# Pre-norm gated state-space layer, then a top-1 routed expert layer

A Trainium2 kernel in raw Bass, and a series of changes to it. Each change is traced through the code, then its result is given.

Tokens are taken in blocks of 512, as four tiles of 128. For each block PE transposes the normalised rows and multiplies by split high and low weights, ACT and DVE copy and split the results, and a doubling scan over `SA` carries the state from block to block. The tail of a block (second normalisation, expert choice, row positions) runs one block later, and Pool scatters the finished rows to per-expert lists in `routed`. After the last block the expert weights are transposed through the five banks of `EBANKS`, the list ends are padded, and slots of 128 rows are loaded, multiplied and stored. Every engine follows its own program, and counting semaphores order all accesses across engines.

## The inputs

The reference program's inputs, by name, type and shape:

~~~text
L0_attn_x: float32 [2, 4096, 512]
L0_attn_A: float32 [128, 128]
L0_attn_B_w: float32 [128, 512]
L0_attn_B_b: float32 [128]
L0_attn_C_w: float32 [512, 128]
L0_attn_C_b: float32 [512]
L0_attn_D_w: float32 [512, 512]
L0_attn_D_b: float32 [512]
L0_attn_s_w1: float32 [256, 512]
L0_attn_s_b1: float32 [256]
L0_attn_s_w2: float32 [128, 256]
L0_attn_s_b2: float32 [128]
L0_attn_g_w: float32 [512, 512]
L0_attn_g_b: float32 [512]
L0_ffn_gate_w: float32 [8, 512]
L0_ffn_expert_w: float32 [8, 512, 512]
~~~

## The kernel

This version passes the check below. Parts that the changes do not touch are left out, as marked.

~~~python
import concourse.bass as bass
from concourse import mybir
from contextlib import ExitStack
def preln_ssm_moe_kernel(nc, x, A, B_w, B_b, C_w, C_b, D_w, D_b, s_w1, s_b1, s_w2, s_b2, g_w, g_b,
                         gate_w, expert_w, out):
    f32, f32r, bf16, i32 = mybir.dt.float32, mybir.dt.float32r, mybir.dt.bfloat16, mybir.dt.int32
    ALU, ACT, AX = mybir.AluOpType, mybir.ActivationFunctionType, mybir.AxisListType
    P = 128
    NB, S, D = x.shape
    NS = A.shape[0]
    DH = s_w1.shape[0]
    E = expert_w.shape[0]
    KD, KH = D // P, DH // P
    EPS = 1e-5
    TB = 512
    SB = TB // NB
    NT = TB // P
    NBLK = NB * S // TB
    LASTB = NBLK - 1
    J = 4
    CH = SB // J
    CW = CH * NB
    EC = (CH + 1) * NB
    KIN = J.bit_length() - 1
    LEVELS = [2 ** i for i in range(CH.bit_length())]
    NSTEP = 1 + KIN + len(LEVELS)
    POWERS = list(range(1, J + 1)) + [J * o for o in LEVELS[1:]]
    RW = D + 4
    MEAN, RSTD, TID = D, D + 1, D + 2
    REG = NB * S + P
    DUMMY = E * REG
    SLOTS = NB * S // P + E - 1
    OOB = NB * S
    RING = 3
    M = 4
    FULL = SLOTS // M
    SC_RANK, SC_COUNT, SC_TURN = 2 * NT * E, 4 * NT * E, 2 * P
    x_t = [x[n].rearrange("(b t p) d -> b p t d", t=SB // P, p=P) for n in range(NB)]
    out_rows = out.rearrange("n s d -> (n s) d")
    routed = nc.dram_tensor("routed_rows", (DUMMY + P, RW), f32, kind="Internal").ap()
    def wait(eng, sem, value):
        if not isinstance(value, int) or value > 0:
            eng.wait_ge(sem, value)
    with ExitStack() as keep:
        def psum(name):
            return keep.enter_context(nc.psum_tensor(name, [P, 512], f32))
        def sem(name):
            return keep.enter_context(nc.semaphore(name))
        def kb(name, shape, dt=f32):
            return keep.enter_context(nc.sbuf_tensor(name, shape, dt))
        Y = [psum(f"y{i}") for i in range(NT)]
        G, TP, SA, SC = psum("gates"), psum("turned"), psum("scan"), psum("scores")
        XT_BANKS = [SA, TP, SC, G]
        raw = kb("raw_weights", [P, RING, KD, D])
        ident = kb("ident", [P, P])
        tri, ones = kb("strictly_before", [P, P], bf16), kb("ones", [P, P], bf16)
        run = kb("list_ends", [P, E])
        e_iota = kb("expert_iota", [P, NT, E])
        end_rows = kb("list_end_rows", [1, E], i32)
# ... lines 60 to 89 left out
        with ExitStack() as main:
            def sb(name, shape, dt=f32):
                return main.enter_context(nc.sbuf_tensor(name, shape, dt))
            def pair(name, shape):
                return sb(name + "_hi", shape, f32r), sb(name + "_lo", shape, f32r)
# ... lines 95 to 97 left out
            AT = pair("A_powers", [P, len(POWERS), NS])
# ... lines 99 to 109 left out
        with ExitStack() as later:
            We = [later.enter_context(nc.sbuf_tensor("expert" + h, [P, E, KD, D], f32r)) for h in ("_hi", "_lo")]
# ... lines 112 to 115 left out
        S_ = {}
# ... lines 117 to 133 left out
        def counted_waits(eng, *waits):
            waits = [(sem, v if isinstance(v, int) else eng.to_reg(v)) for sem, v in waits]
            eng.wait_ge(S_["ident_made"], 1)
            for sem, v in waits:
                wait(eng, sem, v)
        def by_block(bank):
            return bank[:].rearrange("p (k t) -> p k t", k=KD)
        def token_order(t):
            return t[:].rearrange("p (n c j) -> p j c n", n=NB, j=J)
        JOBS = []
# ... lines 144 to 157 left out
        RAW_NEED = [48, 16, 16]
        PREP_BANKS = Y + [G, TP, SA]
        def job_view(j):
            _, _, n, dst = JOBS[j]
            bank = PREP_BANKS[j % len(PREP_BANKS)][:, 0:n]
            return bank.rearrange("p (k e) -> p k e", e=E) if len(dst[0].shape) == 3 else bank
        PK = [1] + [2 ** i for i in range(1, POWERS[-1].bit_length() - 1)]
        def tslot(k):
            i = POWERS.index(k)
            return powT[:, i * NS:(i + 1) * NS]
        def pslot(k):
            i = PK.index(k)
            return raw_A if k == 1 else powP[:, i * NS:(i + 1) * NS]
        ROUNDS = [[("T", 1, 0, 0)], [("T", 2, 1, 1), ("P", 2, 1, 1)],
# ... lines 172 to 174 left out
        PREP = []
        for n in range(max(len(JOBS), len(ROUNDS))):
            PREP += [("job", n)] * (n < len(JOBS)) + [("pow", n)] * (n < len(ROUNDS))
        EBANKS = [G] + Y
        NE = E * KD
        NEB = len(EBANKS)
        E_STEPS = [5, 8, 10, 15]
        def by_pool(n):
            return n < KD or n % 3 == 0
        def pool_count(n):
            return sum(map(by_pool, range(n)))
        def dve_count(n):
            return n - pool_count(n)
        def turn_bank(b, i):
            return SA if isinstance(b, int) and b == LASTB and i % 2 else TP
        block = keep.enter_context(nc.Block())
        @block.sync
        def _(sp):
            def load_x(b):
                wait(sp, S_["xn_ready"], NT * b)
                for n in range(NB):
                    sp.dma_start(xin[:, 2 * n:2 * n + 2, :], x_t[n][b] if isinstance(b, int)
                                 else x_t[n][bass.ds(b, 1)].rearrange("o p t d -> p (o t) d")
                                 ).then_inc(S_["xin_loaded"], 16)
            def load_residual(b, q, turn):
                wait(sp, rows_sent[q], 16 * NT * turn)
                for n in range(NB):
                    sp.dma_start(xrow[q][:, 2 * n:2 * n + 2, 0:D], x_t[n][b] if isinstance(b, int)
                                 else x_t[n][bass.ds(b, 1)].rearrange("o p t d -> p (o t) d")
                                 ).then_inc(xres_loaded[q], 16)
            def load_expert(e):
                sp.dma_start(raw[:, e % RING], expert_w[e].rearrange("(f p) d -> p f d", p=P)
                             ).then_inc(raw_loaded[e % RING], 16)
            sp.dma_start(raw[:, 0, 0:KH], s_w1.rearrange("(f p) d -> p f d", p=P)).then_inc(raw_loaded[0], 16)
            sp.dma_start(raw[:, 0, 2], B_w).then_inc(raw_loaded[0], 16)
            sp.dma_start(raw[:, 0, 3, 0:DH], s_w2).then_inc(raw_loaded[0], 16)
            load_x(0)
            sp.dma_start(raw[:, 1], D_w.rearrange("(f p) d -> p f d", p=P)).then_inc(raw_loaded[1], 16)
            sp.dma_start(raw[:, 2], g_w.rearrange("(f p) d -> p f d", p=P)).then_inc(raw_loaded[2], 16)
            load_residual(0, 0, 0)
            load_x(1)
            load_residual(1, 1, 0)
            load_x(2)
            sp.wait_ge(S_["pad_made"], 1)
            sp.dma_start(routed[DUMMY:DUMMY + P, :], padrow[:]).then_inc(S_["pad_sent"], 16)
            sp.wait_ge(S_["w_turned"], len(JOBS))
            for e in range(RING):
                load_expert(e)
            with sp.Fori(1, NBLK // 2 - 1) as t:
                load_x(t * 2 + 1)
                load_residual(t * 2, 0, t)
                load_x(t * 2 + 2)
                load_residual(t * 2 + 1, 1, t)
            load_x(LASTB)
            load_residual(LASTB - 1, 0, NBLK // 2 - 1)
            load_residual(LASTB, 1, NBLK // 2 - 1)
            def load_experts(first, end):
                for e in range(first, end):
                    sp.wait_ge(S_["expert_turned"], KD * (e - RING + 1))
                    load_expert(e)
            load_experts(RING, RING + E_STEPS[3] // KD)
            sp.wait_ge(S_["ends_ready"], 1)
            for e in range(E):
                end = sp.value_load(end_rows[0:1, e:e + 1], min_val=0, max_val=DUMMY - P)
                sp.dma_start(routed[bass.ds(end, P), :], padrow[:]).then_inc(S_["pad_sent"], 16)
            load_experts(RING + E_STEPS[3] // KD, E)
            for q in range(2):
                sp.wait_ge(rows_sent[q], 16 * NT * NBLK // 2)
            sp.wait_ge(S_["pad_sent"], 16 * (E + 1))
            sp.wait_ge(S_["row_table"], 1)
            def load_slot(s, m):
                row = sp.value_load(slot_row[0:1, bass.ds(s, 1)], min_val=0, max_val=DUMMY)
                wait(sp, S_["slot_result"], s - M + 1)
                wait(sp, S_["slot_ids"], s - M + 1)
                sp.dma_start(rows[m], routed[bass.ds(row, P), :]).then_inc(row_loaded[m], 16)
            for m in range(M):
                load_slot(m, m)
# ... lines 252 to 257 left out
        def _(pool):
# ... lines 259 to 292 left out
            def rstd2(b, q):
                row_i = xrow[q][:].bitcast(i32)[:, :, TID]
                counted_waits(pool, (S_["mv2_ready"], b + 1))
                nc.gpsimd.tensor_scalar(ve2[:], mv2[:, :, 1], EPS, None, ALU.add).then_inc(S_["ve2_ready"], 1)
                nc.gpsimd.tensor_copy(xrow[q][:, :, MEAN], mv2[:, :, 0]).then_inc(S_["mean_copied"], 1)
                pool.wait_ge(S_["ve2_ready"], b + 1)
                nc.gpsimd.tensor_tensor(xrow[q][:, :, RSTD], ve2[:], mhalf[:], ALU.pow).then_inc(S_["rstd2_ready"], 1)
                counted_waits(pool, (S_["ids_ready"], b + 2))
                nc.gpsimd.tensor_scalar(row_i, row_i, float(2 * SB), None, ALU.add).then_inc(S_["ids_ready"], 1)
            def scatter(b, q):
                counted_waits(pool, (S_["dest_ready"], b + 1), (S_["rstd2_ready"], b + 1),
                              (S_["mean_copied"], b + 1), (S_["ids_ready"], b + 3))
                for i in range(NT):
                    nc.gpsimd.indirect_dma_start(
                        out=routed, out_offset=bass.IndirectOffsetOnAxis(ap=dest[q][:, i:i + 1], axis=0),
                        in_=xrow[q][:, i, :], in_offset=None).then_inc(rows_sent[q], 16)
# ... lines 309 to 318 left out
            def body(b, q, turn):
                if not (isinstance(b, int) and b == 0):
                    residual(b - 1, 1 - q)
                    rstd2(b - 1, 1 - q)
                if not (isinstance(b, int) and b == LASTB):
                    rstd1(b + 1)
                if not (isinstance(b, int) and b < 2):
                    scatter(b - 2, q)
                for i in range(NT):
                    bias(b, q, turn, i)
# ... lines 329 to 336 left out
            scatter(LASTB - 1, 0)
            def experts(first, end):
                for n in filter(by_pool, range(first, end)):
                    pool.wait_ge(S_["expert_hi"], n + 1)
                    pool.wait_ge(S_["expert_full"], pool_count(n) + 1)
                    hi, lo = We[0][:, n // KD, n % KD, :], We[1][:, n // KD, n % KD, :]
                    nc.gpsimd.tensor_tensor(lo, lo.bitcast(f32), hi.bitcast(f32), ALU.subtract
                                            ).then_inc(S_["expert_lo_pool"], 1)
            experts(0, E_STEPS[0])
            rstd2(LASTB, 1)
            experts(E_STEPS[0], E_STEPS[-1])
            scatter(LASTB, 1)
            experts(E_STEPS[-1], NE)
            def slot_base(s, m, turn):
                counted_waits(pool, (row_loaded[m], 16 * (turn + 1)), (out_sent[m], 16 * turn))
                nc.gpsimd.tensor_copy(ids[m][:], rows[m].bitcast(i32)[:, TID:TID + 1]).then_inc(S_["slot_ids"], 1)
                pool.wait_ge(S_["slot_norm"], s + 1)
                nc.gpsimd.tensor_tensor(rows[m][:, 0:D], rows[m][:, 0:D], rnorm[m], ALU.add
                                        ).then_inc(S_["slot_base"], 1)
            def slot_store(s, m):
                counted_waits(pool, (S_["slot_result"], s + 1), (S_["slot_ids"], s + 1))
                nc.gpsimd.indirect_dma_start(
                    out=out_rows, out_offset=bass.IndirectOffsetOnAxis(ap=ids[m][:, 0:1], axis=0),
                    in_=res[m], in_offset=None, bounds_check=OOB - 1, oob_is_err=False
                ).then_inc(out_sent[m], 16)
            def slot(s, m, turn):
                slot_base(s, m, turn)
                if not (isinstance(s, int) and s == 0):
                    slot_store(s - 1, (m - 1) % M)
# ... lines 366 to 376 left out
        def _(act):
# ... lines 378 to 389 left out
            for what, n in PREP:
# ... lines 391 to 396 left out
                else:
                    act.wait_ge(S_["w_turned"], n + 1)
                    nc.scalar.activation(JOBS[n][3][0], job_view(n), ACT.Copy).then_inc(S_["w_hi"], 1)
            act.wait_ge(S_["pow_copied"], copied)
            nc.scalar.activation(AT[0][:].rearrange("p k s -> p (k s)"), powT[:, 0:len(POWERS) * NS],
                                 ACT.Copy).then_inc(S_["pow_hi"], 1)
            act.wait_ge(S_["cols_loaded"], 16 * (KH + 2))
            def tail_hi(b, i):
                act.wait_ge(S_["x2T_psum"], NT * b + i + 1)
                nc.scalar.activation(x2T[0][:, :, i % 2 * P:(i % 2 + 1) * P], by_block(turn_bank(b, i)), ACT.Copy
                                     ).then_inc(S_["x2T_hi"], 1)
            def scoresT(b, pair):
                act.wait_ge(S_["scoresT_psum"], 2 * b + pair + 1)
                nc.scalar.activation(scT[:], SC[0:2 * E, SC_TURN:], ACT.Copy).then_inc(S_["scoresT_ready"], 1)
            def gates(b, i):
                act.wait_ge(S_["g_sum"], NT * b + i + 1)
                nc.scalar.activation(gate[:, i, :], gate[:, i, :], ACT.Sigmoid).then_inc(S_["gate_ready"], 1)
            def body(b):
                tail = not (isinstance(b, int) and b == 0)
                for i in range(NT):
                    act.wait_ge(S_["xT_psum"], NT * b + i + 1)
                    nc.scalar.activation(xT[0][:, :, i * P:(i + 1) * P], by_block(XT_BANKS[i]), ACT.Copy
                                         ).then_inc(S_["xT_hi"], 1)
                for m in range(KH):
                    act.wait_ge(S_["s1_psum"], KH * b + m + 1)
                    wait(act, S_["silu_lo"], KH * (b - 1) + m + 1)
                    nc.scalar.activation(silu[:, m, :], (TP, G)[m][:], ACT.Sigmoid, bias=b1[:, m:m + 1]
                                         ).then_inc(S_["s1_sig"], 1)
                    act.wait_ge(S_["silu_ready"], KH * b + m + 1)
                    nc.scalar.activation(sT[0][:, m, :], silu[:, m, :], ACT.Copy).then_inc(S_["silu_hi"], 1)
                act.wait_ge(S_["s2_psum"], b + 1)
                nc.scalar.activation(sel[:], SC[:], ACT.Sigmoid, bias=b2[:]).then_inc(S_["sel_ready"], 1)
                if tail:
                    tail_hi(b - 1, 0)
                    tail_hi(b - 1, 1)
                    scoresT(b - 1, 0)
                    tail_hi(b - 1, 2)
                gates(b, 0)
                if tail:
                    tail_hi(b - 1, 3)
                    scoresT(b - 1, 1)
                gates(b, 1)
                act.wait_ge(S_["h_sum"], b + 1)
                nc.scalar.activation(token_order(hT[0]), z[:], ACT.Copy).then_inc(S_["h_hi"], 1)
                gates(b, 2)
                gates(b, 3)
            body(0)
            body(1)
            with act.Fori(2, NBLK) as b:
                body(b)
            def experts(first, end):
                for n in range(first, end):
                    act.wait_ge(S_["expert_turned"], n + 1)
                    nc.scalar.activation(We[0][:, n // KD, n % KD, :], EBANKS[n % NEB][:], ACT.Copy
                                         ).then_inc(S_["expert_hi"], 1)
                    if by_pool(n):
                        nc.scalar.activation(We[1][:, n // KD, n % KD, :].bitcast(f32), EBANKS[n % NEB][:], ACT.Copy
                                             ).then_inc(S_["expert_full"], 1)
            experts(0, E_STEPS[0])
            for pair in range(2):
                tail_hi(LASTB, 2 * pair)
                tail_hi(LASTB, 2 * pair + 1)
                experts(E_STEPS[pair], E_STEPS[pair + 1])
                scoresT(LASTB, pair)
            experts(E_STEPS[2], NE)
            def slot_hi(s, q):
                act.wait_ge(S_["slot_turned"], s + 1)
                wait(act, S_["slot_psum"], s - 1)
                nc.scalar.activation(x2T[0][:, :, q * P:(q + 1) * P], by_block((TP, SC)[q]), ACT.Copy).then_inc(S_["slot_hi"], 1)
            for s in range(M):
                slot_hi(s, s % 2)
# ... lines 468 to 473 left out
        def _(dve):
            def ln1_stats(b, i):
                if i == 0:
                    dve.wait_ge(S_["xin_loaded"], 16 * NB * (b + 1))
                nc.vector.bn_stats(st1[:, i, :], xin[:, i, :]).then_inc(S_["stats1"], 1)
            def ln1_mv(b):
                counted_waits(dve, (S_["stats1"], NT * (b + 1)), (S_["rstd1_ready"], b))
                for i in range(NT):
                    ins = nc.vector.bn_aggr(mv1[:, i, :], st1[:, i, :])
                ins.then_inc(S_["mv1_ready"], 1)
            def normalise1(b, first=0, end=NT):
                dve.wait_ge(S_["rstd1_ready"], b + 1)
                dve.wait_ge(S_["mv1_ready"], b + 1)
                wait(dve, S_["xT_psum"], NT * b)
                for i in range(first, end):
                    nc.vector.tensor_scalar(xn[:, i, :], xin[:, i, :], mv1[:, i, 0:1], rs1[:, i:i + 1],
                                            ALU.subtract, ALU.mult).then_inc(S_["xn_ready"], 1)
# ... lines 491 to 504 left out
            def split(hi, lo, src, n):
                dve.wait_ge(S_["scan_sum"], n)
                nc.vector.tensor_copy(hi, src).then_inc(S_["scan_hi"], 1)
                dve.wait_ge(S_["scan_hi"], n)
                nc.vector.tensor_tensor(lo, src, hi.bitcast(f32), ALU.subtract).then_inc(S_["scan_lo"], 1)
            def inside(b, k):
                n = NSTEP * b + 2 + k
                o = 2 ** k * CW
                dve.wait_ge(S_["scan_psum"], (NSTEP - 1) * b + k + 1)
                nc.vector.tensor_tensor(z2[:, o:], SA[:, o:], z2[:, o:], ALU.add).then_inc(S_["scan_sum"], 1)
                if k < KIN - 1:
                    split(zp[0][:, o:], zp[1][:, o:], z2[:, o:], n)
                else:
                    split(endp[0][:, NB:], endp[1][:, NB:], z2[:, (J - 1) * CW:], n)
                    nc.vector.tensor_copy(ends[:, NB:], z2[:, (J - 1) * CW:]).then_inc(S_["carry_ready"], 1)
            def over(b, l):
                n = NSTEP * b + 2 + KIN + l
                o = LEVELS[l] * NB
                dve.wait_ge(S_["scan_psum"], (NSTEP - 1) * b + KIN + l + 1)
                if l == 0:
                    dve.wait_ge(S_["carry_ready"], 3 * b + 1)
                nc.vector.tensor_tensor(ends[:, o:], SA[:, o:EC], ends[:, o:], ALU.add).then_inc(S_["scan_sum"], 1)
                split(endp[0][:, o:], endp[1][:, o:], ends[:, o:], n)
            def gate_sum(b, i):
                dve.wait_ge(S_["g_psum"], NT * b + i + 1)
                wait(dve, S_["x1_ready"], NT * (b - 1) + i + 1)
                nc.vector.tensor_tensor(gate[:, i, :], G[:], bias_g[:], ALU.add).then_inc(S_["g_sum"], 1)
            def gated(b):
                for i in range(NT):
                    dve.wait_ge(S_["y_psum"], NT * b + i + 1)
                    dve.wait_ge(S_["bias_gated"], NT * b + i + 1)
                    nc.vector.tensor_tensor(gate[:, i, :], Y[i][:], gate[:, i, :], ALU.mult
                                            ).then_inc(S_["yg_ready"], 1)
            def ln2_stats(b, q, i):
                dve.wait_ge(S_["x1_ready"], NT * b + i + 1)
                nc.vector.bn_stats(st2[:, i, :], xrow[q][:, i, 0:D]).then_inc(S_["stats2"], 1)
            def ln2_mv(b):
                counted_waits(dve, (S_["stats2"], NT * (b + 1)), (S_["rstd2_ready"], b), (S_["mean_copied"], b))
                for i in range(NT):
                    ins = nc.vector.bn_aggr(mv2[:, i, :], st2[:, i, :])
                ins.then_inc(S_["mv2_ready"], 1)
            def normalise2(b, q, first=0, end=NT):
                dve.wait_ge(S_["rstd2_ready"], b + 1)
                dve.wait_ge(S_["mean_copied"], b + 1)
                wait(dve, S_["x2T_psum"], NT * b)
                for i in range(first, end):
                    nc.vector.tensor_scalar(xn2[:, i, :], xrow[q][:, i, 0:D], xrow[q][:, i, MEAN:MEAN + 1],
                                            xrow[q][:, i, RSTD:RSTD + 1], ALU.subtract, ALU.mult
                                            ).then_inc(S_["xn2_ready"], 1)
            def tail_lo(b, i):
                dve.wait_ge(S_["x2T_hi"], NT * b + i + 1)
                hi, lo = [h[:, :, i % 2 * P:(i % 2 + 1) * P] for h in x2T]
                nc.vector.tensor_tensor(lo, by_block(turn_bank(b, i)), hi.bitcast(f32), ALU.subtract
                                        ).then_inc(S_["x2T_lo"], 1)
            def choose(b):
                dve.wait_ge(S_["scores_psum"], 2 * b + 2)
                nc.vector.tensor_reduce(scores[:], SC[:, 0:SC_RANK].rearrange("p (t h e) -> p t e h", h=2, e=E),
                                        AX.X, ALU.add).then_inc(S_["scores_ready"], 1)
                dve.wait_ge(S_["scores_ready"], b + 1)
                nc.vector.tensor_reduce(top[:], scores[:], AX.X, ALU.max).then_inc(S_["top_ready"], 1)
                dve.wait_ge(S_["top_ready"], b + 1)
                nc.vector.tensor_tensor(hit[:], scores[:], top[:].unsqueeze(2).to_broadcast([P, NT, E]), ALU.is_ge
                                        ).then_inc(S_["hit_ready"], 1)
                dve.wait_ge(S_["hit_ready"], b + 1)
                nc.vector.scalar_tensor_tensor(cand[:], hit[:], -float(E), e_iota[:], ALU.mult, ALU.add
                                               ).then_inc(S_["cand_ready"], 1)
                dve.wait_ge(S_["cand_ready"], b + 1)
                nc.vector.tensor_reduce(best[:], cand[:], AX.X, ALU.min).then_inc(S_["best_ready"], 1)
                dve.wait_ge(S_["best_ready"], b + 1)
                nc.vector.tensor_scalar(bounded[:], best[:], -1.0, float(E), ALU.min, ALU.add
                                        ).then_inc(S_["bounded_ready"], 1)
                dve.wait_ge(S_["bounded_ready"], b + 1)
                nc.vector.tensor_tensor(onehot[:], e_iota[:], bounded[:].unsqueeze(2).to_broadcast([P, NT, E]),
                                        ALU.is_equal).then_inc(S_["onehot_ready"], 1)
            def place(b, q, turn):
                ranks = SC[:, SC_RANK:SC_RANK + NT * E].rearrange("p (t e) -> p t e", e=E)
                dve.wait_ge(S_["rank_psum"], b + 1)
                wait(dve, S_["run_ready"], b)
                nc.vector.tensor_tensor(pos[:], ranks, run[:].unsqueeze(1).to_broadcast([P, NT, E]), ALU.add
                                        ).then_inc(S_["pos_ready"], 1)
                dve.wait_ge(S_["pos_ready"], b + 1)
                nc.vector.tensor_tensor(picked[:], pos[:], onehot[:], ALU.mult).then_inc(S_["picked_ready"], 1)
                nc.vector.tensor_tensor(run[:], SC[:, SC_COUNT:SC_COUNT + E], run[:], ALU.add
                                        ).then_inc(S_["run_ready"], 1)
                dve.wait_ge(S_["picked_ready"], b + 1)
                nc.vector.tensor_reduce(dest_f[:], picked[:], AX.X, ALU.add).then_inc(S_["destf_ready"], 1)
                dve.wait_ge(S_["destf_ready"], b + 1)
                wait(dve, rows_sent[q], 16 * NT * turn)
                nc.vector.tensor_copy(dest[q][:], dest_f[:]).then_inc(S_["dest_ready"], 1)
            def body(b, q, turn):
# ... lines 595 to 597 left out
                for i in range(NT):
                    dve.wait_ge(S_["xT_hi"], NT * b + i + 1)
                    nc.vector.tensor_tensor(xT[1][:, :, i * P:(i + 1) * P], by_block(XT_BANKS[i]),
                                            xT[0][:, :, i * P:(i + 1) * P].bitcast(f32), ALU.subtract
                                            ).then_inc(S_["xT_lo"], 1)
                if tail:
                    gated(old)
                if ahead:
                    ln1_stats(b + 1, 0)
                    ln1_stats(b + 1, 1)
                for m in range(KH):
                    dve.wait_ge(S_["s1_sig"], KH * b + m + 1)
                    nc.vector.scalar_tensor_tensor(silu[:, m, :], (TP, G)[m][:], b1[:, m:m + 1], silu[:, m, :],
                                                   ALU.add, ALU.mult).then_inc(S_["silu_ready"], 1)
                    if tail:
                        ln2_stats(old, oldq, 2 * m)
                    dve.wait_ge(S_["silu_hi"], KH * b + m + 1)
                    nc.vector.tensor_tensor(sT[1][:, m, :], silu[:, m, :], sT[0][:, m, :].bitcast(f32),
                                            ALU.subtract).then_inc(S_["silu_lo"], 1)
                    if tail:
                        ln2_stats(old, oldq, 2 * m + 1)
                if tail:
                    ln2_mv(old)
                if ahead:
                    ln1_stats(b + 1, 2)
                    ln1_stats(b + 1, 3)
                    ln1_mv(b + 1)
                if tail:
                    normalise2(old, oldq, 0, 2)
                dve.wait_ge(S_["sel_ready"], b + 1)
                dve.wait_ge(S_["bt_psum"], b + 1)
                for n in range(NB):
                    cols = slice(n * SB, (n + 1) * SB)
                    ins = nc.vector.scalar_tensor_tensor(
                        z[:, :, :, n].rearrange("p j c -> p c j"), SA[:, cols].rearrange("p (c j) -> p c j", j=J),
                        bB[:], sel[:, cols].rearrange("p (c j) -> p c j", j=J), ALU.add, ALU.mult)
                ins.then_inc(S_["scan_sum"], 1)
                split(zp[0][:], zp[1][:], z2, NSTEP * b + 1)
                if tail:
                    tail_lo(old, 0)
                inside(b, 0)
                if tail:
                    normalise2(old, oldq, 2, 3)
                inside(b, 1)
                if tail:
                    tail_lo(old, 1)
                over(b, 0)
                gate_sum(b, 0)
                if tail:
                    normalise2(old, oldq, 3, 4)
                over(b, 1)
                if tail:
                    tail_lo(old, 2)
                over(b, 2)
                if ahead:
                    normalise1(b + 1, 0, 1)
# ... lines 654 to 656 left out
                over(b, 4)
                gate_sum(b, 1)
                over(b, 5)
                if ahead:
                    normalise1(b + 1, 1, NT)
                over(b, 6)
                gate_sum(b, 2)
                if tail:
                    choose(old)
                dve.wait_ge(S_["down_psum"], b + 1)
                nc.vector.tensor_tensor(z2, SA[:], z2, ALU.add).then_inc(S_["h_sum"], 1)
                dve.wait_ge(S_["h_hi"], b + 1)
                nc.vector.tensor_tensor(token_order(hT[1]), z[:], token_order(hT[0]).bitcast(f32), ALU.subtract
                                        ).then_inc(S_["h_lo"], 1)
                nc.vector.tensor_copy(ends[:, 0:NB], ends[:, CH * NB:]).then_inc(S_["carry_ready"], 1)
                for h in endp:
                    ins = nc.vector.tensor_copy(h[:, 0:NB], h[:, CH * NB:].bitcast(f32))
                ins.then_inc(S_["carry_ready"], 1)
# ... lines 675 to 684 left out
            body(LASTB, 1, NBLK // 2 - 1)
            def experts(first, end):
                for n in filter(lambda n: not by_pool(n), range(first, end)):
                    dve.wait_ge(S_["expert_hi"], n + 1)
                    nc.vector.tensor_tensor(We[1][:, n // KD, n % KD, :], EBANKS[n % NEB][:],
                                            We[0][:, n // KD, n % KD, :].bitcast(f32), ALU.subtract
                                            ).then_inc(S_["expert_lo"], 1)
# ... lines 692 to 706 left out
            choose(LASTB)
            place(LASTB, 1, NBLK // 2 - 1)
            dve.wait_ge(S_["run_ready"], NBLK)
            nc.vector.tensor_copy(end_rows[:], run[0:1, :]).then_inc(S_["ends_ready"], 1)
            steps = [0]
            def then(ins):
                steps[0] += 1
                ins.then_inc(S_["table_step"], 1)
                dve.wait_ge(S_["table_step"], steps[0])
            wide = [1, SLOTS, E]
            then(nc.vector.tensor_scalar(zeros[:], run[0:1, :], 0.0, None, ALU.mult))
            then(nc.vector.scalar_tensor_tensor(count[:], e_iota[0:1, 0, :], -float(REG), run[0:1, :],
                                                ALU.mult, ALU.add))
            then(nc.vector.tensor_scalar(tiles_i[:], count[:], float(P - 1), None, ALU.add))
# ... lines 721 to 727 left out
            nc.vector.tensor_scalar(slot_expert[:], slot_e[:], float(E - 1), float(D * KD), ALU.min, ALU.mult
                                    ).then_inc(S_["expert_table"], 1)
            then(nc.vector.tensor_tensor(past_gap[:], past[:], gap[:].unsqueeze(1).to_broadcast(wide), ALU.mult))
            then(nc.vector.tensor_reduce(slot_r[:], past_gap[:], AX.X, ALU.add))
            then(nc.vector.scalar_tensor_tensor(slot_r2[:], slot_iota[:], float(P), slot_r[:], ALU.mult, ALU.add))
            nc.vector.tensor_scalar(slot_row[:], slot_r2[:], float(DUMMY), None, ALU.min).then_inc(S_["row_table"], 1)
            experts(E_STEPS[2], NE)
            def slot_norm(s, m, turn):
                dve.wait_ge(row_loaded[m], 16 * (turn + 1))
                wait(dve, S_["slot_turned"], s - M + 1)
                wait(dve, S_["slot_base"], s - M + 1)
                nc.vector.tensor_scalar(rnorm[m], rows[m][:, 0:D], rows[m][:, MEAN:MEAN + 1],
                                        rows[m][:, RSTD:RSTD + 1], ALU.subtract, ALU.mult
                                        ).then_inc(S_["slot_norm"], 1)
            def slot_lo(s, q):
                dve.wait_ge(S_["slot_hi"], s + 1)
                hi, lo = [h[:, :, q * P:(q + 1) * P] for h in x2T]
                nc.vector.tensor_tensor(lo, by_block((TP, SC)[q]), hi.bitcast(f32), ALU.subtract).then_inc(S_["slot_lo"], 1)
            def slot_sum(s, m, turn):
                dve.wait_ge(S_["slot_psum"], s + 1)
                dve.wait_ge(S_["slot_base"], s + 1)
                wait(dve, out_sent[m], 16 * turn)
                nc.vector.tensor_tensor(res[m], Y[m % 2][:], rows[m][:, 0:D], ALU.add).then_inc(S_["slot_result"], 1)
            def slot(s, m, turn):
# ... lines 752 to 766 left out
        def _(pe):
            def mm3(dst, left, right, first=True, last=True):
                nc.tensor.matmul(dst, left[0], right[0], start=first, stop=False)
                nc.tensor.matmul(dst, left[0], right[1], start=False, stop=False)
                return nc.tensor.matmul(dst, left[1], right[0], start=False, stop=last)
# ... lines 772 to 805 left out
            def gates(b, i, part):
                if part == 0 and i > 0:
                    pe.wait_ge(S_["g_sum"], NT * b + i)
                ins = dense(G, i, GwT, part, True)
                if part == 1:
                    ins.then_inc(S_["g_psum"], 1)
            def y_dense(b, i, part):
                if part == 0:
                    wait(pe, S_["yg_ready"], NT * (b - 1) + i + 1)
                dense(Y[i], i, DwT, part, False)
            def y_state(b):
                pe.wait_ge(S_["h_lo"], b + 1)
                for i in range(NT):
                    mm3(Y[i][:], [h[:, i * P:(i + 1) * P] for h in hT], [h[:] for h in CwT], first=False
                        ).then_inc(S_["y_psum"], 1)
            def tail_turn(b, i):
                pe.wait_ge(S_["xn2_ready"], NT * b + i + 1)
                bank = turn_bank(b, i)
                if i > 0 and turn_bank(b, i - 1) is bank:
                    pe.wait_ge(S_["x2T_lo"], NT * b + i)
                elif i > 1:
                    pe.wait_ge(S_["x2T_lo"], NT * b + i - 1)
                for k in range(KD):
                    ins = nc.tensor.transpose(bank[:, k * P:(k + 1) * P], xn2[:, i, k * P:(k + 1) * P], ident[:])
                ins.then_inc(S_["x2T_psum"], 1)
            def tail_scores(b, pair):
                pe.wait_ge(S_["x2T_lo"], NT * b + 2 * pair + 2)
                hi, lo = x2T
                for k in range(KD):
                    if k == KD - 1:
                        for kl in range(KD):
                            nc.tensor.matmul(SC[0:E, SC_TURN:], gateT[:, kl, 0, :], lo[:, kl, :], start=False, stop=False)
                    ins = nc.tensor.matmul(SC[0:2 * E, SC_TURN:], gateT[:, k].rearrange("p h e -> p (h e)"), hi[:, k, :],
                                           start=(k == 0), stop=(k == KD - 1))
                ins.then_inc(S_["scoresT_psum"], 1)
            def tail_back(b, pair):
                counted_waits(pe, (S_["scoresT_ready"], 2 * b + pair + 1))
                for i in range(2):
                    at = (2 * pair + i) * 2 * E
                    ins = nc.tensor.transpose(SC[:, at:at + 2 * E], scT[:, i * P:(i + 1) * P], ident[0:2 * E, 0:2 * E])
                ins.then_inc(S_["scores_psum"], 1)
            def tail_ranks(b):
                pe.wait_ge(S_["onehot_ready"], b + 1)
# ... lines 849 to 857 left out
            def power(k):
                return [h[:, POWERS.index(k), :] for h in AT]
            def inside(b, k):
                o = 2 ** k
                pe.wait_ge(S_["scan_lo"], NSTEP * b + 1 + k)
                mm3(SA[:, o * CW:], power(o), [h[:, 0:(J - o) * CW] for h in zp]).then_inc(S_["scan_psum"], 1)
            def over(b, l):
                o = LEVELS[l]
                pe.wait_ge(S_["scan_lo"], NSTEP * b + 1 + KIN + l)
                if l == 0:
                    wait(pe, S_["carry_ready"], 3 * b)
                mm3(SA[:, o * NB:EC], power(J * o), [h[:, 0:(CH + 1 - o) * NB] for h in endp]
                    ).then_inc(S_["scan_psum"], 1)
            def down(b):
                pe.wait_ge(S_["scan_lo"], NSTEP * (b + 1))
                for j in range(J):
                    ins = mm3(SA[:, j * CW:(j + 1) * CW], power(j + 1), [h[:, 0:CW] for h in endp])
                ins.then_inc(S_["down_psum"], 1)
            def body(b):
                tail = not (isinstance(b, int) and b == 0)
                free = ((S_["h_sum"], b), (S_["x2T_lo"], NT * (b - 1)), (S_["run_ready"], b - 1), (S_["g_sum"], NT * b))
                for i in range(NT):
                    pe.wait_ge(S_["xn_ready"], NT * b + i + 1)
                    wait(pe, *free[i])
                    for k in range(KD):
                        ins = nc.tensor.transpose(XT_BANKS[i][:, k * P:(k + 1) * P],
                                                  xn[:, i, k * P:(k + 1) * P], ident[:])
                    ins.then_inc(S_["xT_psum"], 1)
                if tail:
                    y_state(b - 1)
                pe.wait_ge(S_["xT_lo"], NT * b + 2)
                for m in range(KH):
                    pe.wait_ge(S_["xT_hi"], NT * (b + 1))
                    for k in range(KD):
                        for h in s1T:
                            nc.tensor.matmul((TP, G)[m][:], h[:, k, m * P:(m + 1) * P], xT[0][:, k, :],
                                             start=(k == 0 and h is s1T[0]), stop=False)
                    pe.wait_ge(S_["xT_lo"], NT * (b + 1))
                    for k in range(KD):
                        ins = nc.tensor.matmul((TP, G)[m][:], s1T[0][:, k, m * P:(m + 1) * P], xT[1][:, k, :],
                                               start=False, stop=(k == KD - 1))
                    ins.then_inc(S_["s1_psum"], 1)
                for k in range(KD):
                    ins = mm3(SA[:], [h[:, k, :] for h in BwT], [h[:, k, :] for h in xT],
                              first=(k == 0), last=(k == KD - 1))
                ins.then_inc(S_["bt_psum"], 1)
                y_dense(b, 0, 0)
                y_dense(b, 0, 1)
                pe.wait_ge(S_["silu_lo"], KH * (b + 1))
                for m in range(KH):
                    ins = mm3(SC[:], [h[:, m, :] for h in s2T], [h[:, m, :] for h in sT],
                              first=(m == 0), last=(m == KH - 1))
                ins.then_inc(S_["s2_psum"], 1)
                y_dense(b, 1, 0)
                if tail:
                    tail_turn(b - 1, 0)
                y_dense(b, 1, 1)
                if isinstance(b, int) and b == 0:
                    pe.wait_ge(S_["pow_lo"], 1)
                inside(b, 0)
                gates(b, 0, 0)
                if tail:
                    tail_turn(b - 1, 1)
                inside(b, 1)
                gates(b, 0, 1)
                over(b, 0)
# ... lines 924 to 956 left out
            def experts(first, end):
                for n in range(first, end):
                    e, k = n // KD, n % KD
                    pe.wait_ge(raw_loaded[e % RING], RAW_NEED[e % RING] + 16 * (e // RING + 1))
                    if n >= NEB and by_pool(n - NEB):
                        pe.wait_ge(S_["expert_full"], pool_count(n - NEB) + 1)
                    elif n >= NEB:
                        pe.wait_ge(S_["expert_lo"], dve_count(n - NEB) + 1)
                    for f in range(KD):
                        ins = nc.tensor.transpose(EBANKS[n % NEB][:, f * P:(f + 1) * P],
                                                  raw[:, e % RING, f, k * P:(k + 1) * P], ident[:])
                    ins.then_inc(S_["expert_turned"], 1)
# ... lines 969 to 1005 left out
            def slot(s, m):
                slot_turn(s, m)
                if not (isinstance(s, int) and s == 0):
                    slot_product(s - 1, (m - 1) % M)
# ... lines 1010 to 1017 left out
_INS = ["x", "A", "B_w", "B_b", "C_w", "C_b", "D_w", "D_b", "s_w1", "s_b1", "s_w2", "s_b2", "g_w", "g_b"]
_NAMES = ["L0_attn_" + n for n in _INS] + ["L0_ffn_gate_w", "L0_ffn_expert_w"]
def kernel(**inputs):
# ... lines 1021 to 1025 left out
    for name in _NAMES:
        a = np.ascontiguousarray(inputs[name])
        arrays[name] = a
        args.append(nc.dram_tensor(name, a.shape, mybir.dt.from_np(a.dtype), kind="ExternalInput").ap())
    shape = arrays["L0_attn_x"].shape
    args.append(nc.dram_tensor("out", shape, mybir.dt.float32, kind="ExternalOutput").ap())
# ... lines 1032 to 1035 left out
~~~

## The check

Each version is built for the chip and then run in the instruction-level simulator with its race detector on. The run must end, and the outputs must be finite and agree with the reference within bounds. A version can fail by a data race (a PSUM bank conflict among them), a semaphore race, a deadlock, NaN or inf, wrong values, a read of memory that it has not written, or a refusal by the build. The simulator fills memory that was never written with NaN and refuses most reads of bytes that still belong to an earlier tile.

## Change 1, to the kernel above

~~~diff
--- before.py
+++ after.py
@@ -178,7 +178,7 @@
         EBANKS = [G] + Y
         NE = E * KD
         NEB = len(EBANKS)
-        E_STEPS = [5, 8, 10, 15]
+        E_STEPS = [8, 11, 15, 20]
         def by_pool(n):
             return n < KD or n % 3 == 0
         def pool_count(n):
@@ -188,6 +188,11 @@
         def turn_bank(b, i):
             return SA if isinstance(b, int) and b == LASTB and i % 2 else TP
         block = keep.enter_context(nc.Block())
+        def send_padding(eng, lists):
+            eng.wait_ge(S_["ends_ready"], 1)
+            for e in lists:
+                end = eng.value_load(end_rows[0:1, e:e + 1], min_val=0, max_val=DUMMY - P)
+                eng.dma_start(routed[bass.ds(end, P), :], padrow[:]).then_inc(S_["pad_sent"], 16)
         @block.sync
         def _(sp):
             def load_x(b):
@@ -228,16 +233,10 @@
             load_x(LASTB)
             load_residual(LASTB - 1, 0, NBLK // 2 - 1)
             load_residual(LASTB, 1, NBLK // 2 - 1)
-            def load_experts(first, end):
-                for e in range(first, end):
-                    sp.wait_ge(S_["expert_turned"], KD * (e - RING + 1))
-                    load_expert(e)
-            load_experts(RING, RING + E_STEPS[3] // KD)
-            sp.wait_ge(S_["ends_ready"], 1)
-            for e in range(E):
-                end = sp.value_load(end_rows[0:1, e:e + 1], min_val=0, max_val=DUMMY - P)
-                sp.dma_start(routed[bass.ds(end, P), :], padrow[:]).then_inc(S_["pad_sent"], 16)
-            load_experts(RING + E_STEPS[3] // KD, E)
+            for e in range(RING, E):
+                sp.wait_ge(S_["expert_turned"], KD * (e - RING + 1))
+                load_expert(e)
+            send_padding(sp, range(0, E, 2))
             for q in range(2):
                 sp.wait_ge(rows_sent[q], 16 * NT * NBLK // 2)
             sp.wait_ge(S_["pad_sent"], 16 * (E + 1))
@@ -342,9 +341,8 @@
                     hi, lo = We[0][:, n // KD, n % KD, :], We[1][:, n // KD, n % KD, :]
                     nc.gpsimd.tensor_tensor(lo, lo.bitcast(f32), hi.bitcast(f32), ALU.subtract
                                             ).then_inc(S_["expert_lo_pool"], 1)
-            experts(0, E_STEPS[0])
             rstd2(LASTB, 1)
-            experts(E_STEPS[0], E_STEPS[-1])
+            experts(0, E_STEPS[-1])
             scatter(LASTB, 1)
             experts(E_STEPS[-1], NE)
             def slot_base(s, m, turn):
@@ -458,7 +456,9 @@
                 tail_hi(LASTB, 2 * pair + 1)
                 experts(E_STEPS[pair], E_STEPS[pair + 1])
                 scoresT(LASTB, pair)
-            experts(E_STEPS[2], NE)
+            experts(E_STEPS[2], E_STEPS[3] + KD)
+            send_padding(act, range(1, E, 2))
+            experts(E_STEPS[3] + KD, NE)
             def slot_hi(s, q):
                 act.wait_ge(S_["slot_turned"], s + 1)
                 wait(act, S_["slot_psum"], s - 1)
@@ -710,8 +710,9 @@
             nc.vector.tensor_copy(end_rows[:], run[0:1, :]).then_inc(S_["ends_ready"], 1)
             steps = [0]
             def then(ins):
+                ins.then_inc(S_["table_step"], 1)
+                experts(E_STEPS[2] + steps[0], E_STEPS[2] + steps[0] + 1)
                 steps[0] += 1
-                ins.then_inc(S_["table_step"], 1)
                 dve.wait_ge(S_["table_step"], steps[0])
             wide = [1, SLOTS, E]
             then(nc.vector.tensor_scalar(zeros[:], run[0:1, :], 0.0, None, ALU.mult))
@@ -731,7 +732,7 @@
             then(nc.vector.tensor_reduce(slot_r[:], past_gap[:], AX.X, ALU.add))
             then(nc.vector.scalar_tensor_tensor(slot_r2[:], slot_iota[:], float(P), slot_r[:], ALU.mult, ALU.add))
             nc.vector.tensor_scalar(slot_row[:], slot_r2[:], float(DUMMY), None, ALU.min).then_inc(S_["row_table"], 1)
-            experts(E_STEPS[2], NE)
+            experts(E_STEPS[2] + steps[0], NE)
             def slot_norm(s, m, turn):
                 dve.wait_ge(row_loaded[m], 16 * (turn + 1))
                 wait(dve, S_["slot_turned"], s - M + 1)
~~~

The change raises E_STEPS, splits the padding DMAs between SP and ACT, moves Pool's rstd2(LASTB, 1) ahead of its experts, and places DVE expert subtractions between table steps in then(). Two things are to be checked: whether ends_ready can be raised without any expert copy that ACT issues after send_padding, and whether DVE's experts calls cover each of its indices once and in order.

`send_padding(act, range(1, E, 2))` stands behind ACT's copies 0 to `E_STEPS[3] + KD - 1` = 23. DVE raises `ends_ready` below `place(LASTB, ...)` and `choose(LASTB)`. `choose` needs `tail_back`, which needs `scoresT(LASTB, 1)`, and ACT issues that behind copy 14. PE's expert run ahead of the ranks (in lines left out) ends at the last entry, 20; transpose n reuses the bank of n - 5, so 19 needs index 14. PE waits there for ACT's `expert_full` or DVE's `expert_lo`, not for Pool, and 14 lies below `E_STEPS[2]` = 15, where DVE's calls below `choose(LASTB)` begin. No copy from 24 on is needed for `ends_ready`.

In `then()` call k, counted from 0, `steps[0]` is still k, so the call takes index 15 + k, skipped if it is Pool's, and only then raises the count. The last call starts at `E_STEPS[2] + steps[0]`, one past the last index used, so from 15 on each index comes once and in order. Subtractions past index 23 need copies behind `send_padding`, whose `ends_ready` was raised above the first `then()`. The even and odd lists together give E paddings, plus the first one: `16 * (E + 1)`.

Verdict: it passes the check.

Result: the version passed the check.

## Change 2, on top of change 1

~~~diff
--- before.py
+++ after.py
@@ -643,8 +643,6 @@
                     tail_lo(old, 1)
                 over(b, 0)
                 gate_sum(b, 0)
-                if tail:
-                    normalise2(old, oldq, 3, 4)
                 over(b, 1)
                 if tail:
                     tail_lo(old, 2)
@@ -710,9 +708,8 @@
             nc.vector.tensor_copy(end_rows[:], run[0:1, :]).then_inc(S_["ends_ready"], 1)
             steps = [0]
             def then(ins):
+                steps[0] += 1
                 ins.then_inc(S_["table_step"], 1)
-                experts(E_STEPS[2] + steps[0], E_STEPS[2] + steps[0] + 1)
-                steps[0] += 1
                 dve.wait_ge(S_["table_step"], steps[0])
             wide = [1, SLOTS, E]
             then(nc.vector.tensor_scalar(zeros[:], run[0:1, :], 0.0, None, ALU.mult))
~~~

The change removes the normalise2(old, oldq, 3, 4) call from the DVE body and takes the expert subtraction out of then(), which now only increments and waits on table_step. Two things are to be checked: whether xn2_ready reaches every count that tail_turn waits for, and whether the DVE experts calls together cover every index counted by expert_lo, including those from E_STEPS[2] on.

In DVE's body for block 1, `old` is 0. The calls left are `normalise2(old, oldq, 0, 2)` and `normalise2(old, oldq, 2, 3)`, which raise `xn2_ready` to 3. `tail_turn(0, 3)` waits for `NT * b + i + 1` = 4. PE stops there, so `x2T_psum` stays at 3, and ACT's `tail_hi(0, 3)` waits for 4.

The next raise of `xn2_ready` would be `normalise2` for block 1, in DVE's next body, and that call first waits for `x2T_psum` 4. DVE does not even get there: `choose(0)` needs `scores_psum` 2, hence `tail_scores(0, 1)`, `x2T_lo` 4, `x2T_hi` 4 and again `x2T_psum` 4. The circle is closed.

The final `experts(E_STEPS[2] + steps[0], NE)` still skips as many indices as there are `then()` calls. Six are printed, so at least 15 to 20 are dropped, and DVE's 16, 17, 19 and 20 are never subtracted. That second fault lies behind the last block; block 1 stops first.

Verdict: it deadlocks.

Result: the version deadlocked.

~~~text
DeadlockException: Deadlock detected!
simulate(): machine quiescent with 18 timeline(s) still parked — deadlock:
  core 0 I-1201: parked on SemWait { wait: SyncWait { sync_type: semaphore, id: 155, ant_name: Some("x2T_psum"), wait_mode: sem_ge_imm, wait_value: Some(4), wait_reg: None }, receive_overhead_ns: 8 }
  core 0 I-1203: parked on DeviceAcquire { device: Engine { engine: Activation, component: WAIT_STAGE }, role: OTHER, parts: DeviceParts { mask: 65535, mode: 0 } }
  core 0 I-1205: parked on DeviceAcquire { device: Engine { engine: Activation, component: WAIT_STAGE }, role: OTHER, parts: DeviceParts { mask: 65535, mode: 0 } }
  core 0 I-1207: parked on DeviceAcquire { device: Engine { engine: Activation, component: WAIT_STAGE }, role: OTHER, parts: DeviceParts { mask: 65535, mode: 0 } }
[cut]
~~~

## Change 3, to the kernel above

This one passes the check and is taken as given; a later change starts from it.

~~~diff
--- before.py
+++ after.py
@@ -420,7 +420,7 @@
                 for m in range(KH):
                     act.wait_ge(S_["s1_psum"], KH * b + m + 1)
                     wait(act, S_["silu_lo"], KH * (b - 1) + m + 1)
-                    nc.scalar.activation(silu[:, m, :], (TP, G)[m][:], ACT.Sigmoid, bias=b1[:, m:m + 1]
+                    nc.scalar.activation(silu[:, m, :], (G, TP)[m][:], ACT.Sigmoid, bias=b1[:, m:m + 1]
                                          ).then_inc(S_["s1_sig"], 1)
                     act.wait_ge(S_["silu_ready"], KH * b + m + 1)
                     nc.scalar.activation(sT[0][:, m, :], silu[:, m, :], ACT.Copy).then_inc(S_["silu_hi"], 1)
@@ -543,11 +543,11 @@
                 for i in range(NT):
                     ins = nc.vector.bn_aggr(mv2[:, i, :], st2[:, i, :])
                 ins.then_inc(S_["mv2_ready"], 1)
-            def normalise2(b, q, first=0, end=NT):
+            def normalise2(b, q):
                 dve.wait_ge(S_["rstd2_ready"], b + 1)
                 dve.wait_ge(S_["mean_copied"], b + 1)
                 wait(dve, S_["x2T_psum"], NT * b)
-                for i in range(first, end):
+                for i in range(NT):
                     nc.vector.tensor_scalar(xn2[:, i, :], xrow[q][:, i, 0:D], xrow[q][:, i, MEAN:MEAN + 1],
                                             xrow[q][:, i, RSTD:RSTD + 1], ALU.subtract, ALU.mult
                                             ).then_inc(S_["xn2_ready"], 1)
@@ -607,7 +607,7 @@
                     ln1_stats(b + 1, 1)
                 for m in range(KH):
                     dve.wait_ge(S_["s1_sig"], KH * b + m + 1)
-                    nc.vector.scalar_tensor_tensor(silu[:, m, :], (TP, G)[m][:], b1[:, m:m + 1], silu[:, m, :],
+                    nc.vector.scalar_tensor_tensor(silu[:, m, :], (G, TP)[m][:], b1[:, m:m + 1], silu[:, m, :],
                                                    ALU.add, ALU.mult).then_inc(S_["silu_ready"], 1)
                     if tail:
                         ln2_stats(old, oldq, 2 * m)
@@ -623,7 +623,7 @@
                     ln1_stats(b + 1, 3)
                     ln1_mv(b + 1)
                 if tail:
-                    normalise2(old, oldq, 0, 2)
+                    normalise2(old, oldq)
                 dve.wait_ge(S_["sel_ready"], b + 1)
                 dve.wait_ge(S_["bt_psum"], b + 1)
                 for n in range(NB):
@@ -636,15 +636,11 @@
                 if tail:
                     tail_lo(old, 0)
                 inside(b, 0)
-                if tail:
-                    normalise2(old, oldq, 2, 3)
                 inside(b, 1)
                 if tail:
                     tail_lo(old, 1)
                 over(b, 0)
                 gate_sum(b, 0)
-                if tail:
-                    normalise2(old, oldq, 3, 4)
                 over(b, 1)
                 if tail:
                     tail_lo(old, 2)
@@ -875,27 +871,24 @@
                 ins.then_inc(S_["down_psum"], 1)
             def body(b):
                 tail = not (isinstance(b, int) and b == 0)
-                free = ((S_["h_sum"], b), (S_["x2T_lo"], NT * (b - 1)), (S_["run_ready"], b - 1), (S_["g_sum"], NT * b))
+                wait(pe, S_["h_sum"], b)
+                wait(pe, S_["g_sum"], NT * b)
+                wait(pe, S_["x2T_lo"], NT * (b - 1))
                 for i in range(NT):
                     pe.wait_ge(S_["xn_ready"], NT * b + i + 1)
-                    wait(pe, *free[i])
+                    if i == NT - 1:
+                        wait(pe, S_["run_ready"], b - 1)
                     for k in range(KD):
                         ins = nc.tensor.transpose(XT_BANKS[i][:, k * P:(k + 1) * P],
                                                   xn[:, i, k * P:(k + 1) * P], ident[:])
                     ins.then_inc(S_["xT_psum"], 1)
                 if tail:
                     y_state(b - 1)
-                pe.wait_ge(S_["xT_lo"], NT * b + 2)
+                pe.wait_ge(S_["xT_lo"], NT * (b + 1))
                 for m in range(KH):
-                    pe.wait_ge(S_["xT_hi"], NT * (b + 1))
                     for k in range(KD):
-                        for h in s1T:
-                            nc.tensor.matmul((TP, G)[m][:], h[:, k, m * P:(m + 1) * P], xT[0][:, k, :],
-                                             start=(k == 0 and h is s1T[0]), stop=False)
-                    pe.wait_ge(S_["xT_lo"], NT * (b + 1))
-                    for k in range(KD):
-                        ins = nc.tensor.matmul((TP, G)[m][:], s1T[0][:, k, m * P:(m + 1) * P], xT[1][:, k, :],
-                                               start=False, stop=(k == KD - 1))
+                        ins = mm3((G, TP)[m][:], [h[:, k, m * P:(m + 1) * P] for h in s1T],
+                                  [h[:, k, :] for h in xT], first=(k == 0), last=(k == KD - 1))
                     ins.then_inc(S_["s1_psum"], 1)
                 for k in range(KD):
                     ins = mm3(SA[:], [h[:, k, :] for h in BwT], [h[:, k, :] for h in xT],
@@ -909,11 +902,11 @@
                               first=(m == 0), last=(m == KH - 1))
                 ins.then_inc(S_["s2_psum"], 1)
                 y_dense(b, 1, 0)
-                if tail:
-                    tail_turn(b - 1, 0)
                 y_dense(b, 1, 1)
                 if isinstance(b, int) and b == 0:
                     pe.wait_ge(S_["pow_lo"], 1)
+                if tail:
+                    tail_turn(b - 1, 0)
                 inside(b, 0)
                 gates(b, 0, 0)
                 if tail:
~~~

## Change 4, on top of change 3

~~~diff
--- before.py
+++ after.py
@@ -50,7 +50,7 @@
             return keep.enter_context(nc.sbuf_tensor(name, shape, dt))
         Y = [psum(f"y{i}") for i in range(NT)]
         G, TP, SA, SC = psum("gates"), psum("turned"), psum("scan"), psum("scores")
-        XT_BANKS = [SA, TP, SC, G]
+        XT_BANKS = [SA, TP, G, SC]
         raw = kb("raw_weights", [P, RING, KD, D])
         ident = kb("ident", [P, P])
         tri, ones = kb("strictly_before", [P, P], bf16), kb("ones", [P, P], bf16)
@@ -602,9 +602,6 @@
                                             ).then_inc(S_["xT_lo"], 1)
                 if tail:
                     gated(old)
-                if ahead:
-                    ln1_stats(b + 1, 0)
-                    ln1_stats(b + 1, 1)
                 for m in range(KH):
                     dve.wait_ge(S_["s1_sig"], KH * b + m + 1)
                     nc.vector.scalar_tensor_tensor(silu[:, m, :], (G, TP)[m][:], b1[:, m:m + 1], silu[:, m, :],
@@ -619,8 +616,8 @@
                 if tail:
                     ln2_mv(old)
                 if ahead:
-                    ln1_stats(b + 1, 2)
-                    ln1_stats(b + 1, 3)
+                    for i in range(NT):
+                        ln1_stats(b + 1, i)
                     ln1_mv(b + 1)
                 if tail:
                     normalise2(old, oldq)
~~~

The change exchanges G and SC in XT_BANKS and moves the first two ln1_stats calls of the next block down beside the other two. Two things are to be checked: whether the transposes into G and SC each follow a wait covering that bank's last reader, and whether xin and st1 hold the right block when the four ln1_stats calls and ln1_mv(b + 1) run.

`XT_BANKS[2]` is now `G` and `XT_BANKS[3]` is `SC`. PE waits for `g_sum` `NT * b` ahead of all four transposes; `gate_sum` raises it four times a block, so block b - 1 has read `G` for the last time. At `i == NT - 1` PE waits for `run_ready` `b - 1`. The add that raises it in `place(b - 2)` reads the counts in `SC`, and it stands behind the `pos_ready` wait that ends the read of the ranks. ACT's `sel` read of `SC` in block b - 1 precedes `sel_ready`, which DVE awaits before `h_sum` b, and PE waits for that too. Both banks are free.

The loop calls `ln1_stats(b + 1, 0)` first, which waits for `xin_loaded` 32(b + 2), both DMAs of block b + 1. `load_x(b + 2)` waits for `xn_ready` 4(b + 2), raised by `normalise1(b + 1)` further down, so `xin` still holds block b + 1. `st1` was last read by `ln1_mv(b)`, earlier on DVE. `ln1_mv(b + 1)` waits for all four `stats1` raises. The waits that the two calls moved past name neither `stats1` nor `mv1_ready`, and `ln1_mv(b + 1)`, which awaits `stats1`, already stood below them.

Verdict: it passes the check.

Result: the version passed the check.

## Change 5, on top of change 1

~~~diff
--- before.py
+++ after.py
@@ -178,7 +178,7 @@
         EBANKS = [G] + Y
         NE = E * KD
         NEB = len(EBANKS)
-        E_STEPS = [8, 11, 15, 20]
+        E_STEPS = [5, 8, 10, 15]
         def by_pool(n):
             return n < KD or n % 3 == 0
         def pool_count(n):
~~~

The change sets E_STEPS back to [5, 8, 10, 15] while the split padding, the reordered Pool calls and the subtractions inside then() stay. Two things are to be checked: whether each expert_hi count awaited inside then() is reached with ACT pausing at send_padding, and whether PE's expert transposes ahead of tail_ranks(LASTB) need only expert_lo counts that DVE raises before choose(LASTB).

ACT runs `experts(E_STEPS[2], E_STEPS[3] + KD)`, copies 10 to 18, and then `send_padding`. Call k of `then()` handles index 10 + k and, unless that index is Pool's, awaits `expert_hi` 11 + k. Calls 0 to 8 are served by copies ahead of the padding. Later calls need copies behind it, but `send_padding` waits only for `ends_ready`, which DVE raised above the first `then()`. Copy 10 + k needs transpose 10 + k, and that needs the bank of index 5 + k, released by an ACT copy or by an earlier DVE subtraction. Every dependence points to a lower index, so each count is reached.

PE's run ahead of the ranks (in lines left out) ends at the last entry, 15. Transpose 14 needs index 9, which is Pool's, so it waits for `expert_full` 6, an ACT copy issued before `scoresT(LASTB, 1)`. Transpose 13 needs index 8: `dve_count(8) + 1` = 4. DVE's indices up to there are 4, 5, 7 and 8, all below `E_STEPS[2]` = 10, where the calls inside `then()` begin. No subtraction from below `choose(LASTB)` is asked for.

Verdict: it passes the check.

Result: the version passed the check.

## Change 6, on top of change 4

~~~diff
--- before.py
+++ after.py
@@ -178,7 +178,7 @@
         EBANKS = [G] + Y
         NE = E * KD
         NEB = len(EBANKS)
-        E_STEPS = [5, 8, 10, 15]
+        E_STEPS = [5, 8, 10, 16]
         def by_pool(n):
             return n < KD or n % 3 == 0
         def pool_count(n):
@@ -221,23 +221,22 @@
             for e in range(RING):
                 load_expert(e)
             with sp.Fori(1, NBLK // 2 - 1) as t:
+                load_residual(t * 2, 0, t)
                 load_x(t * 2 + 1)
-                load_residual(t * 2, 0, t)
+                load_residual(t * 2 + 1, 1, t)
                 load_x(t * 2 + 2)
-                load_residual(t * 2 + 1, 1, t)
+            load_residual(LASTB - 1, 0, NBLK // 2 - 1)
             load_x(LASTB)
-            load_residual(LASTB - 1, 0, NBLK // 2 - 1)
             load_residual(LASTB, 1, NBLK // 2 - 1)
-            def load_experts(first, end):
-                for e in range(first, end):
-                    sp.wait_ge(S_["expert_turned"], KD * (e - RING + 1))
-                    load_expert(e)
-            load_experts(RING, RING + E_STEPS[3] // KD)
+            for e in range(RING, E - 1):
+                sp.wait_ge(S_["expert_turned"], KD * (e - RING + 1))
+                load_expert(e)
             sp.wait_ge(S_["ends_ready"], 1)
             for e in range(E):
                 end = sp.value_load(end_rows[0:1, e:e + 1], min_val=0, max_val=DUMMY - P)
                 sp.dma_start(routed[bass.ds(end, P), :], padrow[:]).then_inc(S_["pad_sent"], 16)
-            load_experts(RING + E_STEPS[3] // KD, E)
+            sp.wait_ge(S_["expert_turned"], KD * (E - RING))
+            load_expert(E - 1)
             for q in range(2):
                 sp.wait_ge(rows_sent[q], 16 * NT * NBLK // 2)
             sp.wait_ge(S_["pad_sent"], 16 * (E + 1))
@@ -653,11 +652,11 @@
                 if ahead:
                     normalise1(b + 1, 1, NT)
                 over(b, 6)
-                gate_sum(b, 2)
                 if tail:
                     choose(old)
                 dve.wait_ge(S_["down_psum"], b + 1)
                 nc.vector.tensor_tensor(z2, SA[:], z2, ALU.add).then_inc(S_["h_sum"], 1)
+                gate_sum(b, 2)
                 dve.wait_ge(S_["h_hi"], b + 1)
                 nc.vector.tensor_tensor(token_order(hT[1]), z[:], token_order(hT[0]).bitcast(f32), ALU.subtract
                                         ).then_inc(S_["h_lo"], 1)
@@ -832,7 +831,7 @@
                                            start=(k == 0), stop=(k == KD - 1))
                 ins.then_inc(S_["scoresT_psum"], 1)
             def tail_back(b, pair):
-                counted_waits(pe, (S_["scoresT_ready"], 2 * b + pair + 1))
+                pe.wait_ge(S_["scoresT_ready"], 2 * b + pair + 1)
                 for i in range(2):
                     at = (2 * pair + i) * 2 * E
                     ins = nc.tensor.transpose(SC[:, at:at + 2 * E], scT[:, i * P:(i + 1) * P], ident[0:2 * E, 0:2 * E])
~~~

The change raises E_STEPS[3] to 16, issues load_residual before load_x on SP, regroups the expert loads around the padding, moves gate_sum(b, 2) later, and waits directly in tail_back. Two things are to be checked: whether the rows_sent count awaited by load_residual is reachable before load_x(t * 2 + 1) is issued, and whether PE's expert transposes ahead of tail_ranks(LASTB) need only earlier expert_lo counts.

On the first trip, t = 1, SP issues `load_residual(2, 0, 1)` first. It waits for `rows_sent[0]` 16 * 4 * 1 = 64, the four DMAs of `scatter(0, 0)`. Pool calls that scatter in its body for block 2, below `rstd1(3)`. `rstd1(3)` has to give `normalise1(3)` its `rs1`, and the variance of block 3 reaches `mv1` only through DVE's `ln1_mv(3)`. That stands behind `ln1_stats(3, 0)`, which waits for `xin_loaded` 16 * 2 * 4 = 128. Blocks 0, 1 and 2 were loaded ahead of the loop, giving 96. The missing 32 come from `load_x(3)`, now queued on SP behind the residual load.

SP waits for Pool, Pool for DVE and DVE for SP. DVE halts above `normalise2` of block 1, so PE starves on `xn2_ready` and ACT on `x2T_psum`.

The last entry 16 is a second fault: transpose 15 needs `expert_lo` 5, index 10, which DVE subtracts only below `choose(LASTB)`. That belongs to the last block; SP already stops on the first trip of its loop.

Verdict: it deadlocks.

Result: the version deadlocked.

~~~text
DeadlockException: Deadlock detected!
simulate(): machine quiescent with 19 timeline(s) still parked — deadlock:
  core 0 I-1324: parked on SemWait { wait: SyncWait { sync_type: semaphore, id: 155, ant_name: Some("x2T_psum"), wait_mode: sem_ge_reg, wait_value: None, wait_reg: Some("Activation_tmp_1321") }, receive_overhead_ns: 8 }
  core 0 I-1326: parked on DeviceAcquire { device: Engine { engine: Activation, component: WAIT_STAGE }, role: OTHER, parts: DeviceParts { mask: 65535, mode: 0 } }
  core 0 I-1895: parked on SemWait { wait: SyncWait { sync_type: semaphore, id: 103, ant_name: Some("xin_loaded"), wait_mode: sem_ge_imm, wait_value: Some(128), wait_reg: None }, receive_overhead_ns: 7 }
[cut]
~~~
